# A change to a kernel

A Trainium2 kernel in raw Bass. Each change is traced through the code before it is run; then its result is given, and at the end why.

## The inputs

From the reference program:

~~~python
kernel_name = 'mk_conv_preact_d2_conv_nchw32_r4_d6d470'
~~~

The reference program's inputs, by name, type and shape:

~~~text
x: float32 [8, 32, 64, 64]
L0_conv_W_ih_f: float32 [64, 32]
L0_conv_W_hh_f: float32 [64, 16]
L0_conv_b_ih_f: float32 [64]
L0_conv_b_hh_f: float32 [64]
L0_conv_W_ih_b: float32 [64, 32]
L0_conv_W_hh_b: float32 [64, 16]
L0_conv_b_ih_b: float32 [64]
L0_conv_b_hh_b: float32 [64]
L0_conv_W_lin: float32 [32, 32]
L0_conv_b_lin: float32 [32]
L1_conv_conv_w: float32 [32, 32, 3, 3]
L1_conv_conv_b: float32 [32]
L1_conv_offx_dw_w: float32 [32, 1, 3, 3]
L1_conv_offx_dw_b: float32 [32]
L1_conv_offx_bn_g: float32 [32]
L1_conv_offx_bn_b: float32 [32]
L1_conv_offx_pw_w: float32 [9, 32, 1, 1]
L1_conv_offx_pw_b: float32 [9]
L1_conv_offy_dw_w: float32 [32, 1, 3, 3]
L1_conv_offy_dw_b: float32 [32]
L1_conv_offy_bn_g: float32 [32]
L1_conv_offy_bn_b: float32 [32]
L1_conv_offy_pw_w: float32 [9, 32, 1, 1]
L1_conv_offy_pw_b: float32 [9]
L1_conv_dscx_w: float32 [32, 32, 9]
L1_conv_dscy_w: float32 [32, 32, 9]
L1_conv_fus_w: float32 [32, 96, 1, 1]
L1_conv_fus_bn_g: float32 [32]
L1_conv_fus_bn_b: float32 [32]
~~~

## The kernel

This version passes the check below. Parts that the changes do not touch are left out, as marked.

~~~python
import concourse.bass as bass
from concourse import mybir
from contextlib import ExitStack
F32 = mybir.dt.float32
BF16 = mybir.dt.bfloat16
P = 128
Q = 4
C = 32
S = 64
PIX = S * S
L = 2 * PIX
HID = 16
K = 9
SEQ = 2 * S
DQ = Q * HID
GROUP = 4
NG = S // GROUP
ROWS = 8
CH = ROWS * S
NCH = L // CH
PAD = S + 2
PARTS = 3
ONE_ROW = 3 * C + PARTS * K
NROW = ONE_ROW + 2
HROWS = ROWS // 2
SL = HROWS * S
NSEL = Q * 4 + 2
GN_EPS = 1e-5
BN_EPS = 1e-5
GN1, GN2, BN, BNF = range(4)
(V_BLIN, V_CONVB, V_FG, V_FB, V_G1, V_G2) = range(6)
V_DWB, V_BNG, V_BNB, V_PWB = 6, 8, 10, 12
NVEC = 14
def build(nc, x, wx, whh, wlin, gate_bias, gate_ind, cw, fus, dsc, dwd, pw, dm, vec, avg, sel, pos, out):
    ACT = mybir.ActivationFunctionType
    ALU = mybir.AluOpType
    AX = mybir.AxisListType
    ds = bass.ds
    ctx = ExitStack()
    with ctx:
        def sb(name, shape, dt=F32):
            return ctx.enter_context(nc.sbuf_tensor(name, shape, dt))
        def sem(name):
            return ctx.enter_context(nc.semaphore(name))
# ... lines 45 to 49 left out
        wc = sb("wc", [P, 2, K * C])
# ... lines 51 to 53 left out
        pws = sb("pws", [P, 2, C])
        y8 = sb("y8", [P, 2, HROWS, Q, C])
        stats = sb("stats", [P, NCH, 6])
        small = sb("small", [P, 41])
# ... lines 58 to 61 left out
        psum = ctx.enter_context(nc.psum_tensor("psum", [P, 8 * CH], F32))
        ps = [psum[:, i * CH:(i + 1) * CH] for i in range(8)]
        xv = xs[:, :].rearrange("p (b f t) -> p b f t", b=2, f=S)
        xg = img[:, 0:L].rearrange("p (b f t) -> p b f t", b=2, f=S)
# ... lines 66 to 69 left out
        o = 0
        def region(n):
            nonlocal o
            o += n
            return wide[:, o - n:o]
        wx_s = region(2 * 4 * DQ).rearrange("p (d g m) -> p d g m", d=2, g=4)
        whh_s = region(4 * P).rearrange("p (g m) -> p g m", g=4)
        wlin_s = region(P)
        gb_f = region(2 * P)[0:12, :].rearrange("p (a m) -> p a m", a=2)
        gb_r = region(P)[0:12, :]
        gb_1 = region(P // 2)[0:12, :].bitcast(BF16)
        gb_2 = region(P // 2)[0:12, :].bitcast(BF16)
        gb_f32 = region(P // 2)
        gb_b = gb_f32.bitcast(BF16)
        gi_f32 = region(2 * GROUP * S)
        gi_b = gi_f32.bitcast(BF16)
        cells = region(2 * 5 * S).rearrange("p (b g n) -> p b g n", b=2, g=5)
        prod = region(2 * 2 * S).rearrange("p (b n) -> p b n", b=2)
        tc_ = region(2 * S).rearrange("p (b n) -> p b n", b=2)
        hst = region(2 * GROUP * SEQ).rearrange("p (s n) -> p s n", s=2 * GROUP)
        xst = region(2 * 2 * GROUP * SEQ).rearrange("p (s d f n) -> p s d f n", s=2, d=2, f=GROUP)
        dsc_s = region(2 * K * P)[0:C, :].rearrange("p (a k m) -> p a k m", a=2, k=K)
        f23_s = region(3 * C)[0:C, :].rearrange("p (a m) -> p a m", a=3)
        assert o <= 2 * L
        h_x = wide[:, 0:L]
        h_y = wide[:, L:2 * L]
        hxv = h_x.rearrange("p (b h w) -> p b h w", b=2, h=S)
        hyv = h_y.rearrange("p (b h w) -> p b h w", b=2, h=S)
        hv = (hxv, hyv)
        o = 0
        wm8 = region(2 * 2 * Q * C).rearrange("p (a e q n) -> p a e q n", a=2, e=2, q=Q)
        wcv = wc[:, :, :].rearrange("p a (k o) -> p a k o", k=K)
        xc = region(2 * SL).rearrange("p (a n) -> p a n", a=2)
        vt = region(2 * 4 * Q * SL).rearrange("p (a k q n) -> p a k q n", a=2, k=4, q=Q)
        v8 = region(2 * 2 * SL).rearrange("p (a q n) -> p a q n", a=2, q=2)
        yt = region(2 * Q * HROWS * P).rearrange("p (a q r m) -> p a q r m", a=2, q=Q, r=HROWS)
        oc = region(SL).bitcast(BF16).rearrange("p (a n) -> p a n", a=2)
        assert o <= 2 * L
        fin = h_y
        of = offs[:, :].bitcast(F32)
        stats_y = of[:, 0:2 * NCH * 6].rearrange("p (n s) -> p n s", s=6)
        cw_s = of[:, 0:K * P].rearrange("p (k m) -> p k m", k=K)
        cwf = of[:, K * P:2 * K * P].rearrange("p (k m) -> p k m", k=K)
        fus_s = of[:, 2 * K * P:2 * K * P + P]
        dmask = seq[0:ONE_ROW + 1, L:L + ONE_ROW + 1].bitcast(BF16).rearrange("p (a n) -> p a n", a=2)
        dwd_s = of[:, L // 2:L // 2 + 2 * K * C].rearrange("p (a k m) -> p a k m", a=2, k=K)
        stats_hy = of[:, L // 2 + 2 * K * C:L // 2 + 2 * K * C + NCH * 6].rearrange("p (n s) -> p n s", s=6)
        ob = [offs[:, a * L:(a + 1) * L] for a in range(2)]
        x_in = [sem(f"x_in{n}") for n in range(4)]; lstm_in = sem("lstm_in"); conv_in = sem("conv_in"); misc_in = sem("misc_in")
        pos_in = sem("pos_in"); dmask_in = sem("dmask_in"); act_turn = sem("act_turn"); stored = sem("stored"); stored_pool = sem("stored_pool")
        mean_in = sem("mean_in"); mean_out = sem("mean_out"); dev_in = sem("dev_in")
        var_out = sem("var_out"); sqrt_in = sem("sqrt_in"); sqrt_out = sem("sqrt_out")
        norm_done = sem("norm_done"); link = sem("link")
        xg_ready = sem("xg_ready"); gb_ready = sem("gb_ready"); gb_zero = sem("gb_zero"); halved = sem("halved")
        gates_ready = [sem(f"gates_ready{b}") for b in range(2)]
        sig_ready = [sem(f"sig_ready{b}") for b in range(2)]
        prod_ready = [sem(f"prod_ready{b}") for b in range(2)]
        c_ready = [sem(f"c_ready{b}") for b in range(2)]
        tc_ready = [sem(f"tc_ready{b}") for b in range(2)]
        h_ready = [sem(f"h_ready{b}") for b in range(2)]
        xst_ready = sem("xst_ready"); x_used = sem("x_used")
        hf_stored = sem("hf_stored"); h_stored = sem("h_stored"); h_last = sem("h_last")
        pool_turn = sem("pool_turn"); pe_turn = sem("pe_turn")
        lin_ready = sem("lin_ready"); x1_ready = sem("x1_ready")
        fuse_mm = sem("fuse_mm"); zeroed = sem("zeroed"); fuse_ev = sem("fuse_ev"); pool_chain = sem("pool_chain")
        pad_zero = sem("pad_zero"); pad_ready = [sem(f"pad_ready{b}") for b in range(2)]
        conv_mm = sem("conv_mm"); conv_ev = sem("conv_ev"); hx_mm = sem("hx_mm"); hx_ev = sem("hx_ev")
        hy_mm = sem("hy_mm"); hy_ev = sem("hy_ev")
        relu_x = sem("relu_x"); relu_y = sem("relu_y")
        off_mm, part1, rest1, part2, rest2, part3 = ([sem(f"{n}{a}") for a in "xy"]
                                                     for n in ("off_mm", "part1", "rest1", "part2", "rest2", "part3"))
        wm_ready = sem("wm_ready")
        xc_ready = sem("xc_ready"); oc_ready = sem("oc_ready"); d_ready = sem("d_ready"); d_read = sem("d_read"); v_ready = sem("v_ready")
        y_ready = sem("y_ready"); y_read_a = sem("y_read_a"); y_read_v = sem("y_read_v"); y8_ready = sem("y8_ready")
        out_ready = sem("out_ready"); out_read = sem("out_read"); fin_relu = sem("fin_relu"); fin_ready = sem("fin_ready")
        def pad_rows(b, row, dy, dx, n):
            return pad[:, b, ds(row + dy, n), dx:dx + S]
        def stream_gates(b, j):
            c0 = (4 * (j // GROUP) + 2 * b) * CH
            return psum[:, c0:c0 + 2 * CH].rearrange("p (g f t) -> p g f t", g=4, f=GROUP)[:, :, j % GROUP]
        UNROLL = 2 * GROUP
        ACT_UNROLL = 2 * UNROLL
        HATS = 9
        def hat_tile(par, i):
            return v8[:, par, :, :] if i == 8 else vt[:, par, i // 2, 2 * (i % 2):2 * (i % 2) + 2, :]
        USES, Y8_USE = 10, 4
        USE_BANK = (0, 1, 2, 0, 1, 2, 0, 1, 2, 1)
        USE_FREE = (-3, 0, -1, 1, 2, 3, 4, 5, 6, 8)
        def hat_use(i):
            return i if i < Y8_USE else i + 1
        Y_BANK, O_BANK = (3, 4, 5, 6), 7
        NORM_BANK = 7
        KINDS = 3
        ROUNDS = 4
        RC = NCH // ROUNDS
        block = ctx.enter_context(nc.Block())
        def load_x(queue, n, qs):
            b, rows = n // 2, slice((n % 2) * S // 2, (n % 2 + 1) * S // 2)
            for q in qs:
                queue.dma_start(xv[C * q:C * q + C, b, rows], x[2 * q + b, :, rows, :]).then_inc(x_in[n], 16)
        def store_out(queue, c, qs, landed):
            b, h0 = c // 4, 16 * (c % 4)
            for q in qs:
                queue.dma_start(out[2 * q + b, :, h0:h0 + 16, :],
                                fin.rearrange("p (b h w) -> p b h w", b=2, h=S)[C * q:C * q + C, b, h0:h0 + 16]
                                ).then_inc(landed, 16)
        @block.sync
        def _(sp):
# ... lines 178 to 186 left out
            for a in range(2):
                sp.dma_start(ob[a][ONE_ROW + 1:ONE_ROW + 2, :], pos.bitcast(BF16)).then_inc(pos_in, 16)
            for c in range(8):
                sp.wait_ge(fin_ready, c + 1)
                store_out(sp, c, (0, 1), stored)
            sp.wait_ge(stored, 16 * 8 * 2)
        @block.gpsimd
        def _(pool):
            chain = [0]
            def step(ins):
                chain[0] += 1
                ins.then_inc(pool_chain, 1)
                pool.wait_ge(pool_chain, chain[0])
            nc.gpsimd.memset(gi_f32, 0.0)
            nc.gpsimd.memset(gb_f32, 0.0).then_inc(gb_zero, 1)
            nc.gpsimd.memset(cells, 0.0)
            nc.gpsimd.memset(hst, 0.0).then_inc(zeroed, 1)
            nc.gpsimd.nop().then_inc(h_stored, 2)
            def stage_x(rows, rows_b, par):
                nc.gpsimd.tensor_copy(xst[:, par, 0].rearrange("p f (b t) -> p f b t", b=2),
                                      xg[:, :, rows, :].rearrange("p b f t -> p f b t"))
                nc.gpsimd.tensor_copy(xst[:, par, 1, ::-1].rearrange("p f (b t) -> p f b t", b=2),
                                      xg[:, :, rows_b, :].rearrange("p b f t -> p f b t")).then_inc(xst_ready, 1)
            def store_h(rows, rows_b, par, count, stores, staged):
                for b in range(2):
                    pool.wait_ge(h_ready[b], count)
                pool.wait_ge(xst_ready, staged)
                pool.sem_inc(pool_turn, 1)
                tile = hst[:, par * GROUP:(par + 1) * GROUP]
                nc.gpsimd.tensor_copy(hall[0:DQ, rows].rearrange("p f b t -> p f (b t)"), tile[0:DQ]).then_inc(hf_stored, 1)
                pool.wait_ge(hf_stored, stores)
                pool.sem_inc(pool_turn, 1)
                nc.gpsimd.tensor_copy(hall[DQ:P, rows_b].rearrange("p f b t -> p f (b t)"), tile[DQ:P, ::-1]
                                      ).then_inc(h_stored, 1)
            def halve(w, by):
                return nc.gpsimd.tensor_scalar(w, w, by, 1.0, ALU.mult, ALU.mult)
            pool.wait_ge(lstm_in, 16 * 5)
            pool.sem_inc(pool_turn, 1)
            halve(wx_s[:, :, 1:4, :], 0.5)
            halve(whh_s[:, 0, :], 0.5)
            halve(whh_s[:, 1:4, :], 0.25)
            halve(wlin_s, 0.5).then_inc(halved, 1)
            pool.wait_ge(xst_ready, 1)
            stage_x(ds(GROUP, GROUP), ds(S - 2 * GROUP, GROUP), 1)
            with pool.Fori(0, NG // 2 - 1) as it:
                for par in range(2):
                    pool.wait_ge(x_used, it * 2 + (par + 1))
                    pool.wait_ge(h_stored, it * 2 + (par + 2))
                    pool.sem_inc(pool_turn, 1)
                    stage_x(ds(it * (2 * GROUP) + (par + 2) * GROUP, GROUP),
                            ds(it * (-2 * GROUP) + (S - (par + 3) * GROUP), GROUP), par)
                    store_h(ds(it * (2 * GROUP) + par * GROUP, GROUP),
                            ds(it * (-2 * GROUP) + (S - (par + 1) * GROUP), GROUP), par,
                            it * (2 * GROUP) + ((par + 1) * GROUP + 1), it * 2 + (par + 1), it * 2 + (par + 3))
            store_h(ds(S - 2 * GROUP, GROUP), ds(GROUP, GROUP), 0, S - GROUP + 1, NG - 1, NG)
            pool.wait_ge(h_stored, 2 + NG - 1)
            pool.wait_ge(x_used, NG)
            nc.gpsimd.memset(pad[:, :, 0:PAD:PAD - 1, :], 0.0).then_inc(pad_zero, 1)
            nc.gpsimd.memset(pad[:, :, 1:1 + S, 0:PAD:PAD - 1], 0.0).then_inc(pad_zero, 1)
            for a in range(2):
                pool.wait_ge(off_mm[a], 2 * ROUNDS)
            step(nc.gpsimd.memset(wm8, 0.0))
            for a in range(2):
                for q in range(Q):
                    s_ = slice(C * q, C * q + C)
                    last = nc.gpsimd.tensor_copy(wm8[s_, a, q % 2, q, :], wcv[s_, a, 8, :])
            last.then_inc(wm_ready, 1)
            pool.wait_ge(wm_ready, 1)
            def chunk(a, b, r, g, fresh):
                for par in range(2):
                    if not fresh:
                        pool.wait_ge(d_ready, r * (2 * HATS) + (2 * HATS * g + HATS * par - HATS))
                    r4 = ds(r * ROWS + (1 + HROWS * par), HROWS)
                    src = pad[:, b, r4, 1:1 + S] if a == 0 else pad[:, b, 1:1 + S, r4].rearrange("p h w -> p w h")
                    nc.gpsimd.tensor_copy(oc[0:NROW, par, :], offs[0:NROW, ds(r * CH + (a * L + b * PIX + par * SL), SL)]
                                          ).then_inc(oc_ready, 1)
                    nc.gpsimd.tensor_copy(xc[:, par, :].rearrange("p (r n) -> p r n", r=HROWS), src).then_inc(xc_ready, 1)
            pool.wait_ge(pos_in, 32)
            for a in range(2):
                pool.wait_ge(part3[a], 2 * ROUNDS)
            for a in range(2):
                for b in range(2):
                    g0 = a * NCH + b * 8
                    if g0 == 0:
                        chunk(a, b, 0, 0, True)
                    if g0 == NCH:
                        pool.wait_ge(y8_ready, 2 * NCH)
                        step(nc.gpsimd.tensor_copy(wc[:, 0, :], wc[:, 1, :]))
                        step(nc.gpsimd.tensor_copy(wm8[:, 0], wm8[:, 1]))
                    with pool.Fori(1 if g0 == 0 else 0, 8) as r:
                        chunk(a, b, r, g0, False)
            for c in range(8):
                pool.wait_ge(fin_ready, c + 1)
                store_out(pool, c, (2, 3), stored_pool)
            pool.wait_ge(stored_pool, 16 * 8 * 2)
        @block.scalar
        def _(act):
            for n in range(4):
                load_x(act, n, (2, 3))
            act.dma_start(vecs[:, :], vec).then_inc(misc_in, 16)
            act.dma_start(avgs[:, :, :], avg).then_inc(misc_in, 16)
            act.dma_start(gb_f, gate_bias).then_inc(lstm_in, 16)
            act.wait_ge(gb_zero, 1)
            act.dma_start(gi_b[0:12, :], gate_ind.bitcast(BF16)).then_inc(lstm_in, 16)
            def norm_sqrt(i, n):
                act.wait_ge(sqrt_in, i + 1)
                nc.scalar.activation(nt[:, 3, 0:n], nt[:, 2, 0:n], ACT.Sqrt).then_inc(sqrt_out, 1)
# ... lines 294 to 304 left out
            def gate_functions(b, j, count):
                act.wait_ge(gates_ready[b], count)
                nc.scalar.activation(cells[:, b, 0:4, :], stream_gates(b, j), ACT.Tanh).then_inc(sig_ready[b], 1)
            def cell_tanh(b, count):
                act.wait_ge(c_ready[b], count)
                nc.scalar.activation(tc_[:, b], cells[:, b, 4, :], ACT.Tanh, scale=0.5).then_inc(tc_ready[b], 1)
            def act_step(j, count):
                for b in range(2):
                    gate_functions(b, j, count)
                    cell_tanh(b, count)
# ... lines 315 to 317 left out
            for a in range(2):
                act.wait_ge(fuse_mm, a + 1)
                nc.scalar.activation(wc[:, a, :], ps[a][:, 0:K * C], ACT.Copy, scale=-1.0).then_inc(fuse_ev, 1)
            act.wait_ge(fuse_mm, 3)
            for n in range(3):
                m = min(4, K - 4 * n) * P
                last = nc.scalar.activation(of[:, K * P + 4 * P * n:K * P + 4 * P * n + m], ps[(2, 3, 6)[n]][:, 0:m], ACT.Copy)
            nc.scalar.activation(cbias, ps[6][:, P:P + 1], ACT.Copy).then_inc(fuse_ev, 1)
            norm_sqrt(GN2, 2)
            act.wait_ge(norm_done, GN2 + 1)
# ... lines 328 to 330 left out
            with act.Fori(0, NCH // 2) as it:
                for par in range(2):
                    act.wait_ge(conv_mm, it * 2 + (par + 1))
                    nc.scalar.activation(acc[:, ds(it * (2 * CH) + par * CH, CH)], ps[par][:, :], ACT.Identity,
                                         bias=cbias[:, 0:1]).then_inc(conv_ev, 1)
                    act.wait_ge(hy_mm, it * 2 + (par + 1))
                    nc.scalar.activation(h_y[:, ds(it * (2 * CH) + par * CH, CH)], ps[4 + par][:, :], ACT.Identity,
                                         bias=vecs[:, V_DWB + 1:V_DWB + 2]).then_inc(hy_ev, 1)
            norm_sqrt(BN, 2)
            def relu_image(b):
                v = h_y[:, b * PIX:(b + 1) * PIX]
                nc.scalar.activation(v, v, ACT.Relu, bias=coef[:, BN, 1, 1:2], scale=coef[:, BN, 0, 1:2]
                                     ).then_inc(relu_y, 1)
            def parts_x(rd):
                for ready, done in ((off_mm[0], part1[0]), (rest1[0], part2[0]), (rest2[0], part3[0])):
                    for n in range(2):
                        act.wait_ge(ready, 2 * rd + n + 1)
                        nc.scalar.activation(ob[0][0:ONE_ROW + 1, (RC * rd + 2 * n) * CH:(RC * rd + 2 * n + 2) * CH],
                                             psum[0:ONE_ROW + 1, 2 * n * CH:(2 * n + 2) * CH], ACT.Identity,
                                             bias=vecs[0:ONE_ROW + 1, V_PWB:V_PWB + 1]).then_inc(done, 1)
            act.wait_ge(norm_done, BN + 1)
            relu_image(0)
            parts_x(0)
            relu_image(1)
            for rd in range(1, ROUNDS):
                parts_x(rd)
            with act.Fori(0, 2 * NCH) as g:
                for par in range(2):
                    act.wait_ge(y_ready, g * (2 * Q) + (par * Q + 1))
                    nc.scalar.activation(yt[:, par, 0, :, :], ps[Y_BANK[0]].rearrange("p (r m) -> p r m", r=HROWS),
                                         ACT.Copy).then_inc(y_read_a, 1)
                    for u in range(USES):
                        if u == Y8_USE:
                            act.wait_ge(y8_ready, g * 2 + (par + 1))
                            nc.scalar.activation(y8[:, par, :, :, :],
                                                 ps[USE_BANK[u]].rearrange("p (r q m) -> p r q m", r=HROWS, q=Q),
                                                 ACT.Copy).then_inc(d_read, 1)
                        else:
                            i = u if u < Y8_USE else u - 1
                            act.wait_ge(d_ready, g * (2 * HATS) + (par * HATS + i + 1))
                            nc.scalar.activation(hat_tile(par, i), ps[USE_BANK[u]].rearrange("p (q n) -> p q n", q=2),
                                                 ACT.Abs).then_inc(d_read, 1)
            norm_sqrt(BNF, 1)
            act.wait_ge(norm_done, BNF + 1)
            for c in range(8):
                v = ds(c * (L // 8), L // 8)
                nc.scalar.activation(fin[:, v], acc[:, v], ACT.Relu, bias=coef[:, BNF, 1, 0:1],
                                     scale=coef[:, BNF, 0, 0:1]).then_inc(fin_relu, 1)
        @block.vector
        def _(dve):
            chain = [0]
            def step(ins):
                chain[0] += 1
                ins.then_inc(link, 1)
                dve.wait_ge(link, chain[0])
            def norm(i, n, eps, gamma, beta):
                v = nc.vector
                m, var = mv[:, 0:n, 0], mv[:, 0:n, 1]
                t = [nt[:, j, 0:n] for j in range(8)]
                sc, sh = coef[:, i, 0, 0:n], coef[:, i, 1, 0:n]
                gm, gv = ps[NORM_BANK][:, 0:n], ps[NORM_BANK][:, 8:8 + n]
                v.tensor_copy(t[0], m).then_inc(mean_in, 1)
                dve.wait_ge(mean_out, i + 1)
                step(v.tensor_copy(t[6], gm))
                step(v.tensor_tensor(t[1], m, t[6], ALU.subtract))
                step(v.tensor_tensor(t[1], t[1], t[1], ALU.mult))
                v.tensor_tensor(t[1], t[1], var, ALU.add).then_inc(dev_in, 1)
                dve.wait_ge(var_out, i + 1)
                v.tensor_scalar(t[2], gv, float(eps), None, ALU.add).then_inc(sqrt_in, 1)
                dve.wait_ge(sqrt_out, i + 1)
                step(v.reciprocal(t[4], t[3]))
                step(v.tensor_tensor(t[5], t[4], t[4], ALU.mult))
                step(v.tensor_tensor(t[5], t[5], t[2], ALU.mult))
                step(v.tensor_scalar(t[5], t[5], -0.5, 1.5, ALU.mult, ALU.add))
                step(v.tensor_tensor(sc, t[4], t[5], ALU.mult))
                if gamma is not None:
                    step(v.tensor_tensor(sc, sc, gamma, ALU.mult))
                step(v.tensor_tensor(t[7], t[6], sc, ALU.mult))
                if beta is None:
                    ins = v.tensor_scalar(sh, t[7], -1.0, None, ALU.mult)
                else:
                    ins = v.tensor_tensor(sh, beta, t[7], ALU.subtract)
                ins.then_inc(norm_done, 1)
                dve.wait_ge(norm_done, i + 1)
            def stats_of(src, b, lo=0, hi=NCH // 2):
                for r in range(lo, hi):
                    n = b * (NCH // 2) + r
                    last = nc.vector.bn_stats(stats[:, n, :], src(b, r))
                return last
            def aggregate(n):
                for j in range(n):
                    k = NCH // n
                    last = nc.vector.bn_aggr(mv[:, j, :], stats[:, j * k:(j + 1) * k, :])
                step(last)
            flat = lambda t: (lambda b, r: t[:, b * PIX + r * CH:b * PIX + (r + 1) * CH])
            for n in range(4):
                dve.wait_ge(x_in[n], 16 * Q)
                last = stats_of(flat(xs), n // 2, (n % 2) * 4, (n % 2) * 4 + 4)
            step(last)
            aggregate(2)
            dve.wait_ge(misc_in, 32)
# ... lines 432 to 435 left out
            dve.wait_ge(gb_zero, 1)
            step(nc.vector.tensor_tensor(gb_r, gb_f[:, 0, :], gb_f[:, 1, :], ALU.add))
            step(nc.vector.tensor_copy(gb_1, gb_r))
            step(nc.vector.scalar_tensor_tensor(gb_r, gb_1, vecs[0:12, V_G1:V_G1 + 1], gb_r, ALU.mult, ALU.add))
            step(nc.vector.tensor_copy(gb_2, gb_r))
            nc.vector.scalar_tensor_tensor(gb_b[0:12, :], gb_2, vecs[0:12, V_G2:V_G2 + 1], gb_r,
                                           ALU.mult, ALU.add).then_inc(gb_ready, 1)
# ... lines 443 to 450 left out
            def cell(b, count):
                dve.wait_ge(sig_ready[b], count)
                nc.vector.scalar_tensor_tensor(prod[:, b].rearrange("p (g n) -> p g n", g=2), cells[:, b, 1:3, :], 1.0,
                                               cells[:, b, 0:5:4, :], ALU.add, ALU.mult).then_inc(prod_ready[b], 1)
                dve.wait_ge(prod_ready[b], count)
                nc.vector.scalar_tensor_tensor(cells[:, b, 4, :], prod[:, b, S:2 * S], 0.5, prod[:, b, 0:S],
                                               ALU.mult, ALU.add).then_inc(c_ready[b], 1)
            def hidden(b, j, count, group=None):
                if group is not None:
                    dve.wait_ge(h_stored, group)
                dve.wait_ge(tc_ready[b], count)
                nc.vector.scalar_tensor_tensor(hst[:, j, b * S:(b + 1) * S], cells[:, b, 3, :], 1.0, tc_[:, b],
                                               ALU.add, ALU.mult).then_inc(h_ready[b], 1)
            def dve_step(j, count, group):
                for b in range(2):
                    cell(b, count)
                    hidden(b, j, count, group if b == 0 and j % GROUP == 0 else None)
# ... lines 468 to 476 left out
            def stats_x1(c):
                dve.wait_ge(x1_ready, 4 + 4 * (c + 1))
                for b in range(2):
                    last = nc.vector.bn_stats(stats[:, b * (NCH // 2) + c, :], flat(xs)(b, c))
                return last
# ... lines 482 to 498 left out
            for n in range(NCH):
                v = h_x[:, n * CH:(n + 1) * CH]
                dve.wait_ge(hx_mm, n + 1)
                nc.vector.tensor_scalar(v, ps[2 + n % 2][:, :], vecs[:, V_DWB:V_DWB + 1], None, ALU.add).then_inc(hx_ev, 1)
                dve.wait_ge(hy_ev, n + 1)
                nc.vector.bn_stats(stats_hy[:, n, :], h_y[:, n * CH:(n + 1) * CH])
# ... lines 505 to 510 left out
            def relu_round(rd):
                v = h_x[:, rd * RC * CH:(rd + 1) * RC * CH]
                step(nc.vector.tensor_scalar(v, v, coef[:, BN, 0, 0:1], coef[:, BN, 1, 0:1], ALU.mult, ALU.add))
                nc.vector.tensor_scalar(v, v, 0.0, None, ALU.max).then_inc(relu_x, 1)
            def parts_y(rd):
                for ready, done in ((off_mm[1], part1[1]), (rest1[1], part2[1]), (rest2[1], part3[1])):
                    for n in range(2):
                        dve.wait_ge(ready, 2 * rd + n + 1)
                        nc.vector.tensor_scalar(ob[1][0:ONE_ROW + 1, (RC * rd + 2 * n) * CH:(RC * rd + 2 * n + 2) * CH],
                                                psum[0:ONE_ROW + 1, (RC + 2 * n) * CH:(RC + 2 * n + 2) * CH],
                                                vecs[0:ONE_ROW + 1, V_PWB + 1:V_PWB + 2], None, ALU.add).then_inc(done, 1)
# ... lines 522 to 527 left out
            def hats(r, g, par, between=None):
                for i in range(HATS):
                    if i in (0, 1, 3):
                        evac_y(r, g, par, (0, 1, 3).index(i) + 1)
                    v = hat_tile(par, i)
                    dve.wait_ge(d_read, r * (2 * USES) + (g * 2 * USES + par * USES + hat_use(i) + 1))
                    nc.vector.tensor_scalar(v, v, 1.0, 1.0, ALU.min, ALU.subtract).then_inc(v_ready, 1)
                    if i == 6 and between is not None:
                        gather(*between)
            def evac_y(r, g, par, q):
                dve.wait_ge(y_ready, r * (2 * Q) + (g * 2 * Q + par * Q + q + 1))
                nc.vector.tensor_copy(yt[:, par, q, :, :], ps[Y_BANK[q]].rearrange("p (r m) -> p r m", r=HROWS)
                                      ).then_inc(y_read_v, 1)
            def sums_of(a, b, r, par):
                r4 = ds(r * ROWS + HROWS * par, HROWS)
                return accv[:, b, r4, :] if a == 0 else accv[:, b, :, r4].rearrange("p h w -> p w h")
            def gather(a, b, r, par, count, before=None):
                dve.wait_ge(out_ready, count)
                if before is not None:
                    dve.wait_ge(out_read, count + 1)
                v = sums_of(a, b, r, par)
                nc.vector.tensor_tensor(v, ps[O_BANK][:, 0:SL].rearrange("p (r n) -> p r n", r=HROWS), v,
                                        ALU.add).then_inc(out_read, 1)
                if before is not None:
                    slot_stats(*before)
            def slot_stats(b, r, par):
                return nc.vector.bn_stats(stats_y[:, ds(r * 2 + (b * NCH + par), 1), :].rearrange("p o s -> p (o s)"),
                                          sums_of(1, b, r, par))
            dve.wait_ge(part3[0], 2 * ROUNDS)
            for a in range(2):
                for b in range(2):
                    g0 = a * NCH + b * 8
                    def chunk(r, rprev, ahead):
                        if ahead:
                            before = (a, b, rprev, 1, r * 2 + 2 * g0, (b, rprev, 0) if a == 1 else None)
                        elif g0:
                            last = (g0 // 8 - 1) % 2
                            before = ((g0 // 8 - 1) // 2, last, 7, 1, 2 * g0, (last, 7, 0) if g0 > NCH else None)
                        else:
                            before = None
                        hats(r, g0, 0, before)
                        hats(r, g0, 1, (a, b, r, 0, r * 2 + (2 * g0 + 1),
                                        None if a == 0 else (b, rprev, 1) if ahead else (0, 7, 1) if b == 1 else None))
# ... lines 571 to 583 left out
        def _(pe):
            mm = nc.tensor.matmul
            def norm_mm(i, n):
                m = avgs[:, 0 if i <= GN2 else 1, :]
                pe.wait_ge(mean_in, i + 1)
                mm(ps[NORM_BANK][:, 0:n], m, nt[:, 0, 0:n], start=True, stop=True).then_inc(mean_out, 1)
                pe.wait_ge(dev_in, i + 1)
                mm(ps[NORM_BANK][:, 8:8 + n], m, nt[:, 1, 0:n], start=True, stop=True).then_inc(var_out, 1)
            pe.wait_ge(misc_in, 32)
            norm_mm(GN1, 2)
# ... lines 594 to 606 left out
            def gates_h(b, j, count):
                pe.wait_ge(h_ready[b], count)
                pe.sem_inc(pe_turn, 1)
                gates = stream_gates(b, j)
                for g in range(4):
                    for d in range(2):
                        half = slice(DQ * d, DQ * d + DQ)
                        last = mm(gates[half, g], whh_s[:, g, half],
                                  hst[:, (j - 1) % UNROLL, b * S:(b + 1) * S], start=False, stop=True,
                                  skip_group_check=True)
                last.then_inc(gates_ready[b], 1)
# ... lines 618 to 623 left out
            def pe_step(j, count, group):
                for b in range(2):
                    gates_h(b, j, count)
                    if group is not None:
                        gates_x(b, j % GROUP, 1 - j // GROUP, group)
# ... lines 629 to 633 left out
            for st in range(UNROLL):
                pe_step(st, S - UNROLL + st + 1, NG if st < GROUP else None)
            def fuse(t):
                for a in range(2):
                    last = mm(ps[a][:, t * C:(t + 1) * C], dsc_s[:, a, t, :], f23_s[:, a, :], start=(t == 0), stop=(t == K - 1))
                    if t == K - 1:
                        last.then_inc(fuse_mm, 1)
                mm(ps[(2, 3, 6)[t // 4]][:, (t % 4) * P:(t % 4 + 1) * P], cw_s[:, t, :], fus_s, start=(t % 4 == 0),
                   stop=(t % 4 == 3))
            pe.wait_ge(conv_in, 16 * 7)
            pe.wait_ge(h_stored, 2 + NG - 1)
            pe.wait_ge(h_last, 1)
            for n in range(NCH):
                pe.wait_ge(x1_ready, 2 * n + 2)
                mm(ps[4 + n % 2], wlin_s, seq[:, n * 4 * SEQ:(n + 1) * 4 * SEQ], start=True, stop=True).then_inc(lin_ready, 1)
                if 1 <= n <= K:
                    fuse(n - 1)
            mm(ps[6][:, P:P + 1], fus_s, vecs[:, V_CONVB:V_CONVB + 1], start=False, stop=True).then_inc(fuse_mm, 1)
            norm_mm(GN2, 2)
            pe.wait_ge(fuse_ev, 3)
            for n in range(NCH):
# ... lines 655 to 661 left out
                for t in range(K):
                    for j in range(KINDS):
                        for q in range(Q):
                            rows, to = slice(C * q, C * q + C), (q + j) % Q
                            w = cwf[rows, t, rows] if j == 0 else dwd_s[rows, j - 1, t, :]
                            last = mm(ps[2 * j + n % 2][C * to:C * to + C, :], w,
                                      pad[rows, b, r0 + t // 3:r0 + t // 3 + ROWS, t % 3:t % 3 + S],
                                      start=(t == 0), stop=(t == K - 1))
# ... lines 670 to 674 left out
            for rd in range(ROUNDS):
# ... lines 676 to 678 left out
                for n in range(RC):
                    if rd > 0 and n % 2 == 0:
                        for a in range(2):
                            pe.wait_ge(part3[a], 2 * rd - 2 + n // 2 + 1)
                    r0 = slice((n0 + n) * ROWS, (n0 + n + 1) * ROWS)
                    for a in range(2):
                        for q in range(Q):
                            at = (q + a + 1) % Q
                            rows = slice(C * at, C * at + C)
                            rhs = hv[0][rows, b, r0, :] if a == 0 else hv[1][rows, b, :, r0].rearrange("p h w -> p w h")
                            last = mm(ps[RC * a + n][C * q:C * q + C, :], pws[rows, a, :], rhs, start=True, stop=True)
                        if n % 2 == 1:
                            last.then_inc(off_mm[a], 1)
                for m, (ready, done) in enumerate(((part1, rest1), (part2, rest2))):
                    for n in range(RC):
                        for a in range(2):
                            if n % 2 == 0:
                                pe.wait_ge(ready[a], 2 * rd + n // 2 + 1)
                            last = mm(ps[RC * a + n][0:ONE_ROW + 1, :], dmask[:, m, :],
                                      ob[a][0:ONE_ROW + 1, (RC * rd + n) * CH:(RC * rd + n + 1) * CH],
                                      start=False, stop=True, skip_group_check=True)
                            if n % 2 == 1:
                                last.then_inc(done[a], 1)
            COLUMN_TILES = [slice(C * j, C * j + C) for j in range(4)]
            def free_bank(s, slots, u):
                if not (isinstance(s, int) and (s + slots) * USES + USE_FREE[u] <= 0):
                    pe.wait_ge(d_read, s * USES + (slots * USES + USE_FREE[u]))
            def dist(s, slots, par, i):
                free_bank(s, slots, hat_use(i))
                bank = ps[USE_BANK[hat_use(i)]]
                for e in range(2):
                    k = 4 * Q + e if i == 8 else 4 * (2 * (i % 2) + e) + i // 2
                    for c in COLUMN_TILES:
                        last = mm(bank[c, e * SL:(e + 1) * SL], sels[:, k, c], oc[0:NROW, par, :],
                                  start=(e == 0), stop=(e == 1))
                last.then_inc(d_ready, 1)
            def project(s, slots, par):
                if not (isinstance(s, int) and s + slots < 1):
                    pe.wait_ge(y_read_a, s + slots)
                    pe.wait_ge(y_read_v, s * (Q - 1) + slots * (Q - 1))
                for r in range(HROWS):
                    for e in range(2):
                        for q in range(Q):
                            c = slice(C * q, C * q + C)
                            last = mm(ps[Y_BANK[q]][S * e:S * e + S, r * P:(r + 1) * P], xc[c, par, r * S:(r + 1) * S],
                                      wcv[c, 0, e:8:2, :], start=(r == 0), stop=(r == HROWS - 1))
                            if e == 1 and r == HROWS - 1:
                                last.then_inc(y_ready, 1)
            def project_last(s, slots, par):
                free_bank(s, slots, Y8_USE)
                for r in range(HROWS):
                    x_r = xc[:, par, r * S:(r + 1) * S]
                    for j, c in enumerate(COLUMN_TILES):
                        half = slice((j % 2) * C, (j % 2) * C + C)
                        last = mm(ps[USE_BANK[Y8_USE]][c, r * P:(r + 1) * P], x_r[:, half], wm8[:, 0, j // 2],
                                  start=(r == 0), stop=(r == HROWS - 1))
                last.then_inc(y8_ready, 1)
            GROUPS = HROWS * 5
            GROUPS_AFTER = (0, 3, 3, 2, 1, 3, 3, 3, 2, 0)
            def product(s, slots, par, group):
                k, r = group // HROWS, group % HROWS
                if group == 0:
                    pe.wait_ge(y_read_a, s + (slots + 1))
                    pe.wait_ge(y_read_v, s * (Q - 1) + (slots + 1) * (Q - 1))
                    pe.wait_ge(out_read, s + (slots + 2))
                if r == 0:
                    pe.wait_ge(v_ready, s * HATS + (slots * HATS + min(2 * k + 2, HATS)))
                    if k == 4:
                        pe.wait_ge(d_read, s * USES + (slots * USES + Y8_USE + 1))
                cols = slice(r * S, (r + 1) * S)
                for q in range(Q):
                    w, v = ((y8[:, par, r, q, :], v8[:, par, q // 2, cols]) if k == 4 else
                            (yt[:, par, q, r, k * C:(k + 1) * C], vt[:, par, k, q, cols]))
                    last = mm(ps[O_BANK][C * q:C * q + C, cols], w, v, start=(group == 0), stop=(group == GROUPS - 1))
                if group == GROUPS - 1:
                    last.then_inc(out_ready, 1)
            def slot(s, slots, par, ahead):
                nslots = 0 if slots is None else slots + 1
                if ahead:
                    pe.wait_ge(xc_ready, s + (nslots + 1))
                    pe.wait_ge(oc_ready, s + (nslots + 1))
                    project(s, nslots, 1 - par)
                for u in range(USES):
                    if ahead and u == Y8_USE:
                        project_last(s, nslots, 1 - par)
                    elif ahead:
                        dist(s, nslots, 1 - par, u if u < Y8_USE else u - 1)
                    if slots is not None:
                        g0 = sum(GROUPS_AFTER[:u])
                        for group in range(g0, g0 + GROUPS_AFTER[u]):
                            product(s, slots, par, group)
            pe.wait_ge(pos_in, 32)
            for a in range(2):
                pe.wait_ge(part3[a], 2 * ROUNDS)
            pe.wait_ge(wm_ready, 1)
            slot(0, None, 1, True)
            with pe.Fori(0, 2 * NCH - 1) as g:
                for par in range(2):
                    slot(g * 2, par, par, True)
            slot(4 * NCH - 2, 0, 0, True)
            slot(4 * NCH - 2, 1, 1, False)
            norm_mm(BNF, 1)
def layout(inputs):
    import numpy as np
    f = np.float32
    g = {k: np.asarray(v) for k, v in inputs.items()}
    order = (2, 0, 1, 3)
    wx = np.zeros((P, 2, 4, DQ), f)
    whh = np.zeros((P, 4, P), f)
    wlin = np.zeros((P, P), f)
    gb = np.zeros((12, 2, P), f)
    for q in range(Q):
        for d, n in enumerate("fb"):
            hid = slice(q * HID, (q + 1) * HID)
            col = slice(d * DQ + q * HID, d * DQ + (q + 1) * HID)
            wih, wh = g[f"L0_conv_W_ih_{n}"], g[f"L0_conv_W_hh_{n}"]
            for j, t in enumerate(order):
                wx[q * 32:(q + 1) * 32, d, j, hid] = wih[t * HID:(t + 1) * HID].T
                whh[col, j, col] = wh[t * HID:(t + 1) * HID].T
# ... lines 798 to 802 left out
    for p in range(PARTS):
        for j in range(4):
            gi[4 * p + j, j * GROUP * S:(j + 1) * GROUP * S] = 1 if j == 0 else 0.5
    cw = np.zeros((P, K, P), f)
    fus = np.zeros((P, P), f)
    fw = g["L1_conv_fus_w"][:, :, 0, 0]
    for q in range(Q):
        s = slice(q * 32, (q + 1) * 32)
        for t in range(9):
            cw[s, t, s] = g["L1_conv_conv_w"][:, :, t // 3, t % 3]
# ... lines 813 to 819 left out
    vec = np.zeros((P, NVEC), f)
    for a, n in enumerate("xy"):
        w = g[f"L1_conv_dsc{n}_w"]
        pww, pwb = g[f"L1_conv_off{n}_pw_w"][:, :, 0, 0], g[f"L1_conv_off{n}_pw_b"]
        for q in range(Q):
            s = slice(q * 32, (q + 1) * 32)
            for k in range(K):
                dsc[:, a, k, s] = w[:, :, k]
# ... lines 828 to 837 left out
    for q in range(Q):
        s = slice(q * 32, (q + 1) * 32)
        vec[s, V_BLIN] = g["L0_conv_b_lin"]
        vec[s, V_CONVB] = g["L1_conv_conv_b"]
# ... lines 842 to 850 left out
    for n in range(NSEL):
        for e in range(2):
            q, k = (n // 4, 2 * (n % 4) + e) if n < 4 * Q else (2 * (n - 4 * Q) + e, 8)
            for p in range(PARTS):
                sel[C * q + p * K + k, n, e * S:(e + 1) * S] = 1
# ... lines 856 to 862 left out
    pos = np.tile(np.arange(S), L // S)[None].astype(f)
# ... lines 864 to 866 left out
def kernel(**inputs):
# ... lines 868 to 873 left out
    for name, a in layout(inputs).items():
        a = _np.ascontiguousarray(a)
        arrays[f"in_{name}_dram"] = a
        args[name] = nc.dram_tensor(f"in_{name}_dram", a.shape, _mybir.dt.from_np(a.dtype), kind="ExternalInput").ap()
    args["fus"] = (args["fus"], args.pop("f23"))
    out = nc.dram_tensor("out_0_dram", (2 * Q, C, S, S), _mybir.dt.float32, kind="ExternalOutput").ap()
# ... lines 880 to 883 left out
~~~

## The check

Each version is built for the chip and then run in the instruction-level simulator with its race detector on. The run must end, and the outputs must be finite and agree with the reference within bounds. A version can fail by a data race, a semaphore race, a deadlock, NaN or inf, wrong values, a read of memory that it has not written, or a refusal by the build. The simulator fills memory that was never written with NaN and refuses most reads of bytes that still belong to an earlier tile.

## Change 1, to the kernel above

~~~diff
--- before.py
+++ after.py
@@ -97,7 +97,6 @@
         hyv = h_y.rearrange("p (b h w) -> p b h w", b=2, h=S)
         hv = (hxv, hyv)
         o = 0
-        wm8 = region(2 * 2 * Q * C).rearrange("p (a e q n) -> p a e q n", a=2, e=2, q=Q)
         wcv = wc[:, :, :].rearrange("p a (k o) -> p a k o", k=K)
         xc = region(2 * SL).rearrange("p (a n) -> p a n", a=2)
         vt = region(2 * 4 * Q * SL).rearrange("p (a k q n) -> p a k q n", a=2, k=4, q=Q)
@@ -138,7 +137,7 @@
         relu_x = sem("relu_x"); relu_y = sem("relu_y")
         off_mm, part1, rest1, part2, rest2, part3 = ([sem(f"{n}{a}") for a in "xy"]
                                                      for n in ("off_mm", "part1", "rest1", "part2", "rest2", "part3"))
-        wm_ready = sem("wm_ready")
+        y8_zero = sem("y8_zero"); y8_half = sem("y8_half")
         xc_ready = sem("xc_ready"); oc_ready = sem("oc_ready"); d_ready = sem("d_ready"); d_read = sem("d_read"); v_ready = sem("v_ready")
         y_ready = sem("y_ready"); y_read_a = sem("y_read_a"); y_read_v = sem("y_read_v"); y8_ready = sem("y8_ready")
         out_ready = sem("out_ready"); out_read = sem("out_read"); fin_relu = sem("fin_relu"); fin_ready = sem("fin_ready")
@@ -152,7 +151,7 @@
         HATS = 9
         def hat_tile(par, i):
             return v8[:, par, :, :] if i == 8 else vt[:, par, i // 2, 2 * (i % 2):2 * (i % 2) + 2, :]
-        USES, Y8_USE = 10, 4
+        USES, Y8_USE = 10, 0
         USE_BANK = (0, 1, 2, 0, 1, 2, 0, 1, 2, 1)
         USE_FREE = (-3, 0, -1, 1, 2, 3, 4, 5, 6, 8)
         def hat_use(i):
@@ -199,6 +198,7 @@
                 pool.wait_ge(pool_chain, chain[0])
             nc.gpsimd.memset(gi_f32, 0.0)
             nc.gpsimd.memset(gb_f32, 0.0).then_inc(gb_zero, 1)
+            nc.gpsimd.memset(y8[:, :, :, :, :], 0.0).then_inc(y8_zero, 1)
             nc.gpsimd.memset(cells, 0.0)
             nc.gpsimd.memset(hst, 0.0).then_inc(zeroed, 1)
             nc.gpsimd.nop().then_inc(h_stored, 2)
@@ -245,13 +245,6 @@
             nc.gpsimd.memset(pad[:, :, 1:1 + S, 0:PAD:PAD - 1], 0.0).then_inc(pad_zero, 1)
             for a in range(2):
                 pool.wait_ge(off_mm[a], 2 * ROUNDS)
-            step(nc.gpsimd.memset(wm8, 0.0))
-            for a in range(2):
-                for q in range(Q):
-                    s_ = slice(C * q, C * q + C)
-                    last = nc.gpsimd.tensor_copy(wm8[s_, a, q % 2, q, :], wcv[s_, a, 8, :])
-            last.then_inc(wm_ready, 1)
-            pool.wait_ge(wm_ready, 1)
             def chunk(a, b, r, g, fresh):
                 for par in range(2):
                     if not fresh:
@@ -270,9 +263,8 @@
                     if g0 == 0:
                         chunk(a, b, 0, 0, True)
                     if g0 == NCH:
-                        pool.wait_ge(y8_ready, 2 * NCH)
+                        pool.wait_ge(y_ready, Q * 2 * NCH)
                         step(nc.gpsimd.tensor_copy(wc[:, 0, :], wc[:, 1, :]))
-                        step(nc.gpsimd.tensor_copy(wm8[:, 0], wm8[:, 1]))
                     with pool.Fori(1 if g0 == 0 else 0, 8) as r:
                         chunk(a, b, r, g0, False)
             for c in range(8):
@@ -354,22 +346,24 @@
             relu_image(1)
             for rd in range(1, ROUNDS):
                 parts_x(rd)
+            act.wait_ge(y8_zero, 1)
             with act.Fori(0, 2 * NCH) as g:
                 for par in range(2):
-                    act.wait_ge(y_ready, g * (2 * Q) + (par * Q + 1))
-                    nc.scalar.activation(yt[:, par, 0, :, :], ps[Y_BANK[0]].rearrange("p (r m) -> p r m", r=HROWS),
-                                         ACT.Copy).then_inc(y_read_a, 1)
-                    for u in range(USES):
-                        if u == Y8_USE:
-                            act.wait_ge(y8_ready, g * 2 + (par + 1))
-                            nc.scalar.activation(y8[:, par, :, :, :],
-                                                 ps[USE_BANK[u]].rearrange("p (r q m) -> p r q m", r=HROWS, q=Q),
-                                                 ACT.Copy).then_inc(d_read, 1)
-                        else:
-                            i = u if u < Y8_USE else u - 1
-                            act.wait_ge(d_ready, g * (2 * HATS) + (par * HATS + i + 1))
-                            nc.scalar.activation(hat_tile(par, i), ps[USE_BANK[u]].rearrange("p (q n) -> p q n", q=2),
-                                                 ACT.Abs).then_inc(d_read, 1)
+                    act.wait_ge(y8_ready, g * 2 + (par + 1))
+                    for e in range(2):
+                        half = slice(S * e, S * e + S)
+                        last = nc.scalar.activation(y8[half, par, :, e:Q:2, :],
+                                                    ps[USE_BANK[Y8_USE]][half, 0:2 * HROWS * C].rearrange(
+                                                        "p (r q m) -> p r q m", r=HROWS, q=2), ACT.Copy)
+                    last.then_inc(d_read, 1)
+                    for i in range(HATS):
+                        act.wait_ge(d_ready, g * (2 * HATS) + (par * HATS + i + 1))
+                        nc.scalar.activation(hat_tile(par, i), ps[USE_BANK[hat_use(i)]].rearrange("p (q n) -> p q n", q=2),
+                                             ACT.Abs).then_inc(d_read, 1)
+                        if i == 0:
+                            act.wait_ge(y_ready, g * (2 * Q) + (par * Q + 1))
+                            nc.scalar.activation(yt[:, par, 0, :, :], ps[Y_BANK[0]].rearrange("p (r m) -> p r m", r=HROWS),
+                                                 ACT.Copy).then_inc(y_read_a, 1)
             norm_sqrt(BNF, 1)
             act.wait_ge(norm_done, BNF + 1)
             for c in range(8):
@@ -716,7 +710,19 @@
                 if not (isinstance(s, int) and s + slots < 1):
                     pe.wait_ge(y_read_a, s + slots)
                     pe.wait_ge(y_read_v, s * (Q - 1) + slots * (Q - 1))
+                free_bank(s, slots, Y8_USE)
                 for r in range(HROWS):
+                    pair = (0, 1) if r < 2 else (2, 3)
+                    if r == 2:
+                        pe.wait_ge(y8_half, s + (slots + 1))
+                    for r8 in (r * 2 % HROWS, r * 2 % HROWS + 1):
+                        for q in pair:
+                            c, e = slice(C * q, C * q + C), q % 2
+                            at = (2 * r8 + q // 2) * C
+                            last = mm(ps[USE_BANK[Y8_USE]][S * e:S * e + S, at:at + C], xc[c, par, r8 * S:(r8 + 1) * S],
+                                      wcv[c, 0, 8, :], start=(r8 == 0 and q < 2), stop=True, skip_group_check=True)
+                        if r8 == HROWS - 1:
+                            last.then_inc(y8_half if r < 2 else y8_ready, 1)
                     for e in range(2):
                         for q in range(Q):
                             c = slice(C * q, C * q + C)
@@ -724,17 +730,8 @@
                                       wcv[c, 0, e:8:2, :], start=(r == 0), stop=(r == HROWS - 1))
                             if e == 1 and r == HROWS - 1:
                                 last.then_inc(y_ready, 1)
-            def project_last(s, slots, par):
-                free_bank(s, slots, Y8_USE)
-                for r in range(HROWS):
-                    x_r = xc[:, par, r * S:(r + 1) * S]
-                    for j, c in enumerate(COLUMN_TILES):
-                        half = slice((j % 2) * C, (j % 2) * C + C)
-                        last = mm(ps[USE_BANK[Y8_USE]][c, r * P:(r + 1) * P], x_r[:, half], wm8[:, 0, j // 2],
-                                  start=(r == 0), stop=(r == HROWS - 1))
-                last.then_inc(y8_ready, 1)
             GROUPS = HROWS * 5
-            GROUPS_AFTER = (0, 3, 3, 2, 1, 3, 3, 3, 2, 0)
+            GROUPS_AFTER = (0, 2, 2, 3, 2, 3, 2, 3, 3, 0)
             def product(s, slots, par, group):
                 k, r = group // HROWS, group % HROWS
                 if group == 0:
@@ -759,10 +756,8 @@
                     pe.wait_ge(oc_ready, s + (nslots + 1))
                     project(s, nslots, 1 - par)
                 for u in range(USES):
-                    if ahead and u == Y8_USE:
-                        project_last(s, nslots, 1 - par)
-                    elif ahead:
-                        dist(s, nslots, 1 - par, u if u < Y8_USE else u - 1)
+                    if ahead and u != Y8_USE:
+                        dist(s, nslots, 1 - par, u - 1)
                     if slots is not None:
                         g0 = sum(GROUPS_AFTER[:u])
                         for group in range(g0, g0 + GROUPS_AFTER[u]):
@@ -770,7 +765,6 @@
             pe.wait_ge(pos_in, 32)
             for a in range(2):
                 pe.wait_ge(part3[a], 2 * ROUNDS)
-            pe.wait_ge(wm_ready, 1)
             slot(0, None, 1, True)
             with pe.Fori(0, 2 * NCH - 1) as g:
                 for par in range(2):
~~~

### Trace

1. The hunks in order.
 - The `wm8` region (512 fp32) goes; `xc`, `vt`, `v8`, `yt`, `oc` move down in `wide`.
 - `wm_ready` is replaced by `y8_zero` and `y8_half`.
 - `Y8_USE` goes from 4 to 0, which alters `hat_use`.
 - Pool gains a `memset` of `y8` and loses the building of `wm8`. At `g0 == NCH` it waits on `y_ready` instead of `y8_ready`.
 - ACT waits `y8_zero`, evacuates `y8` first in two half-partition copies, and writes `yt` after hat 0.
 - PE's `project` gains 16 small matmuls per slot into bank 0, with a wait on `y8_half`. `project_last` goes.
 - `GROUPS_AFTER` changes, `slot` calls `dist(u - 1)`, and the `wm_ready` wait goes.

2. Regions. The sizes are now xc 512, vt 8192, v8 1024, yt 4096, oc 256, in all 14080 of 16384. Do the moved bytes meet live `h_x` or `h_y`? Pool writes `xc` and `oc` only after `off_mm[a] >= 2 * ROUNDS` for both a, which are the last matmuls reading `hv`. ACT and DVE write `vt` and `yt` only behind `d_ready` and `y_ready`, which PE raises after `xc_ready`. So the `off_mm` wait that stays in Pool covers the moved tiles.

3. Layout of y8. In the old form, partitions 64e..64e+63 of `y8[:, par, r, q, :]` held the projection of q where q % 2 == e, and zero elsewhere, because `wm8` was filled at `[s_, a, q % 2, q]`. The new matmul for q writes `[S * e:S * e + S, at:at + C]` with e = q % 2 and `at = (2 * r8 + q // 2) * C`.
 - q=0, r8=0: columns 0..31, partitions 0..63. q=2, r8=0: columns 32..63, same partitions. q=3, r8=3: columns 224..255, partitions 64..127.
 - ACT reads 0:256 as (r, 2, m) into `y8[half, par, :, e:Q:2, :]`, so index i lands on q = e + 2i. This matches.
 - The other q of each half stay zero from the memset. ACT waits `y8_zero` before the loop, and PE reads y8 only after a later `d_read`, so the zeros are ordered too. Printed code writes `y8` nowhere else; some definitions are left out.

4. Which (r8, q) pairs are issued? r=0: r8 0,1 with q 0,1. r=1: r8 2,3 with q 0,1, then `y8_half`. r=2: `r * 2 % HROWS` = 0, so r8 0,1 with q 2,3. r=3: r8 2,3 with q 2,3, then `y8_ready`. All 16 pairs occur once.

5. Written bits. `start=(r8 == 0 and q < 2)`: q=0 clears quadrants 0 and 1 of bank 0, q=1 clears 2 and 3. Does a later start erase anything? The q=1 start touches only its own quadrants. Every other matmul goes to columns whose bits are clear, and overwrites. No column is written twice in one half, so no sum with old data arises.

6. Row tiles. q=0 and q=2 are different row tiles writing quadrants 0 and 1 of one bank. The Trainium skill's PSUM page says such writes, if simultaneous, collide. Between them stands `pe.wait_ge(y8_half, s + (slots + 1))`. The increment sits on q=1, r8=3; is q=0, r8=3 finished then? The TensorE page says matmuls start and complete in program order, so it is. q=0 and q=1 together use different quadrants. AWS's tiling guide states the restriction per bank, while the measured collision is per bank and quadrant; the convolution here also sends four row tiles into four quadrants of one bank. Counts: first slot waits 1; g=0, par=0 waits 2; the last project (s=62, slots=1) waits 64, with 64 slots in all. The `xc` operands lie at partitions 32q, outputs at 0 or 64 with M=64, the same shape of tile as the Y projection.

7. Reuse of banks 0 to 2. `free_bank` for u=0 waits 10n - 3, that is use 6 of slot n-1, the last user of bank 0. For slot 0 no wait is needed: `part3` waits cover the earlier ACT and DVE reads. Others: u=1 (bank 1) waits 10n, the previous u=9. u=2 waits 10n-1, the previous u=8. u=3 waits 10n+1, the y8 read. u=4..8 wait for u-3; u=9 waits 10n+8, that is u=7. All agree with `USE_BANK`. ACT's `d_read` order is y8, then hats 0..8 as uses 1..9, and `hat_use(i)` is now i+1 for all i. DVE's waits become 10n + i + 2, which are those counts.

8. The two ACT copies share one increment on the second. ScalarE's queue is strict FIFO, and the first copy is ahead. Both start at legal partitions 0 and 64, fp32 from PSUM to SBUF, three free dimensions. The memset of `y8` has as many dimensions as the removed `memset(wm8)`, on an engine that may write SBUF.

9. Overwrite of `y8[par]` for slot n against `product` of slot n-2. That product is issued in the preceding `slot` call, before `project(n)`, and `y8_ready` for n rises after it in PE order. ACT writes behind `y8_ready >= n + 1`. Ordered. `yt[par, 0]` is covered in the same manner by `y_ready`.

10. Products. `GROUPS_AFTER` sums to 0+2+2+3+2+3+2+3+3+0 = 20 = `GROUPS`. For k=4 the wait is `d_read` 10(n-1)+1, the y8 copy of that slot, plus `v_ready` 9.

11. Could the new ACT order deadlock? ACT in slot n needs `y8_ready`, `d_ready` 9n+1, then `y_ready`. PE raises `y8_ready` and `y_ready` in `project(n)`, which waits for `y_read_a` n and `y_read_v` 3n, both of slot n-1, and for `d_read` 10n-3. Then dist 0 waits 10n, also slot n-1. Product n-1 group 0 waits `y_read_a` n, `y_read_v` 3n and `out_read` n+1, the last being the gather of slot n-2, which DVE does in slot n-1. DVE's slot n gather after hat 6 needs all 20 groups of n-1, ending at u=8; dist u=8 needs only `d_read` 10n+6, which ACT supplies without DVE. No cycle. The first slot has no products, and the last call has no `project`.

12. Weight swap. Pool waits `y_ready` 4*32 = 128, the last Y matmul (r=3, e=1, q=3) of slot 31, issued after the y8 matmuls of that slot. Both kinds of reader of `wcv[..., 0, ...]` have finished. Slot 32 needs `xc_ready` 33, which follows the copy and its `step`. The first reads of `wc` are covered by `fuse_ev >= 3` on PE, so losing `wm_ready` exposes nothing. `xc[par]` reuse waits for 9(m-1) of `d_ready`, and dist follows `project`, so the new reads of `xc` are behind it.

13. Weighing. No fault is found. The riskiest new access is q=2 and q=3 writing quadrants that q=0 and q=1 wrote from other row tiles; `pe.wait_ge(y8_half, s + (slots + 1))` closes it. What remains is an unseen use of `y8` in the lines left out. The forecast is that the version passes.

Verdict before the run: it passes the check (chance of passing: 88 in 100).

### Result

The version passed the check. It also gave the right result on a Trainium2 chip.

## Why change 1 passed

A near version failed with a data race:

~~~text
RaceCondition: Single-core race (core 0)
WRITE(wc) without proper synchronization with prior op READ(wc) which is PE instruction #9539, but this WRITE is only synchronized with PE instructions through #9538.
Prior Instruction I-5213 :  PE Matmult out=[dt.float32@psum_set+1920:[[4096, 64], [1, 128]]] in=[dt.float32@wc_set:[[576, 32], [64, 4], [1, 32]], dt.float32@wide_set+448:[[16384, 32], [1, 64]]] start_tensor_calc=False stop_tensor_calc=True tile_size=(32, 64) tile_position=(0, 0) 
Current Instruction I-356 :  PL TensorCopy wait:S[y8_ready]>=32 out=[dt.float32@wc_set:[[576, 128], [1, 288]]] in=[dt.float32@wc_set+288:[[576, 128], [1, 288]]]  update:S[pool_chain]++1
~~~

From that version to this one:

~~~diff
--- before.py
+++ after.py
@@ -264,5 +264,5 @@
                         chunk(a, b, 0, 0, True)
                     if g0 == NCH:
-                        pool.wait_ge(y8_ready, 2 * NCH)
+                        pool.wait_ge(y_ready, Q * 2 * NCH)
                         step(nc.gpsimd.tensor_copy(wc[:, 0, :], wc[:, 1, :]))
                     with pool.Fori(1 if g0 == 0 else 0, 8) as r:
~~~

The fragile place is Pool's `step(nc.gpsimd.tensor_copy(wc[:, 0, :], wc[:, 1, :]))`, which overwrites weights that PE reads through `wcv`. In the kernel before the change, `project_last` raised `y8_ready` after all of `project`, so `pool.wait_ge(y8_ready, 2 * NCH)` covered the Y matmuls too. The change moves the y8 matmuls inside `project`. At r=3 `y8_ready` now rises before the eight Y matmuls of that r (two e, four q).

The near version kept the old wait. Its message shows TensorCopy I-356 with `S[y8_ready]>=32`, ordered only through PE #9538, against Matmult I-5213, #9539. The offsets fit slot 31: psum 1920 = 3*512 + 3*128 (bank 3, r=3), and `wide` 448 = 256 + 3*64 (par 1, r=3). With output partitions 0..63, that is e=0, q=0, the first Y matmul after the increment.

`pool.wait_ge(y_ready, Q * 2 * NCH)` waits for 4*32 = 128, raised last by r=3, e=1, q=3. The Trainium skill's TensorE page says matmuls complete in program order, so that increment covers every earlier reader of `wc`. The message gives the race; code and page give the cure.

The trace in hindsight. The forecast was right. Step 12 decided it: `y_ready` 128 is the last Y matmul of slot 31, after that slot's y8 matmuls. The near version's race confirms that this was a real risk. Step 6 closes the row-tile risk by `y8_half` (1, 2, 64), step 7 the bank reuse, step 10 the sum of 20. Two steps lean on left-out lines: step 3 for other uses of `y8`, and step 11, where tying `out_read` n+1 to the gather of slot n-2 needs two increments that are not printed. The pass, and the right result on the chip, settle these doubts for this kernel.

To carry over. When matmuls that raise a semaphore are moved ahead of other readers of the same weights, recheck every wait that used that semaphore to permit overwriting the weights, and find the PE reader that is now last.
